# Two graph layers: edge sums, adjacency products, layer norms, GELU and MLP

A Trainium2 kernel in raw Bass, and a series of changes to it. Each change is traced through the code, then its result is given.

The kernel takes edges in `NG` groups of 512: one-hot matmuls sum edge features into `aggT` and count source and target pairs in `A16`, while `u1` products, transposes and pieces of `A16` times `Hh` and `Hl` fill spare tensor-engine time. Layer one then runs block by block over `NT` = 10 node blocks: `map_agg`, GELU, two normalisations and a transpose, split over the tensor, scalar, vector and pool engines in loops with fixed lags. A second adjacency product and an MLP finish the work. Buffers are placed by hand, PSUM banks are shared between phases, and all ordering between engines comes from counting semaphores. A folded sum of adjacency counts above `COUNT_MAX` takes an extra correction branch.

## The inputs

The reference program's inputs, by name, type and shape:

~~~text
x: float32 [1250, 512]
src: int32 [40000]
dst: int32 [40000]
edge_attr_512: float32 [40000, 512]
L0_gnn_Wm: float32 [512, 512]
L0_gnn_bm: float32 [512]
L0_gnn_Wu: float32 [512, 1024]
L0_gnn_bu: float32 [512]
L0_gnn_gamma: float32 [512]
L0_gnn_beta: float32 [512]
L1_gnn_W1: float32 [512, 1024]
L1_gnn_b1: float32 [1024]
L1_gnn_W2: float32 [1024, 512]
L1_gnn_b2: float32 [512]
L1_gnn_eps: float32 [1]
~~~

## The kernel

This version passes the check below. Parts that the changes do not touch are left out, as marked.

~~~python
from contextlib import ExitStack
import concourse.bass as bass
from concourse import mybir
F32 = mybir.dt.float32
F32R = mybir.dt.float32r
BF16 = mybir.dt.bfloat16
I32 = mybir.dt.int32
U16 = mybir.dt.uint16
ALU = mybir.AluOpType
ACT = mybir.ActivationFunctionType
AX = mybir.AxisListType
P = 128
SUB = 4
SLOTS = 4
HOTS = 3
SUM_HOTS = 3
TURNS = 2
W = 22
QUAD = 32
EPS = 1e-5
COUNT_MAX = 4096
PREP_SPANS = 4
PREP_KEYS = 11
PREP_OFFS = 15
PREP_ALL = 17
def gnn_kernel(nc, x, src, dst, edge, Wm, bm, Wu, bu, gamma, beta, W1, b1, W2, b2, eps, out):
    N, D = x.shape
    E = edge.shape[0]
    HID = W1.shape[1]
    NT = -(-N // P)
    NP = NT * P
    TAIL = N - (NT - 1) * P
    FC = D // P
    KC = HID // P
    GE = SUB * P
    NG = -(-E // GE)
    ETAIL = E - (NG - 1) * GE
    GP = NG + 1
    HB = NT
    KW = HB * W
    AW = NP + W
    SWD = NP + QUAD
    QS = [(0, 512), (512, 512), (1024, 256)]
    NQ = len(QS)
    XW = 256
    NX = NP // XW
    WU_ORDER = list(range(FC, 2 * FC)) + list(range(FC))
    assert ETAIL % 2 == 0 and ETAIL <= GE // 2 and D == GE and FC == 4 and sum(n for _, n in QS) == NP
    assert len(QS) == 3 and QS[2][1] * 2 == 512 and KW <= 256 and NT == 10
    EAGER = FC - 1
    MOMENTS = 7
    COUNTED = [min(NG, (4 * (n + 1) + 2) // 3) for n in range(NG)]
    COUNTS = [list(range(COUNTED[n - 1] if n else 0, COUNTED[n])) for n in range(NG)]
    FULL = COUNTED.index(NG)
    H0_AT = list(range(2, 2 + NT))
    T_AT = [4, 5, 6] + list(range(9, 9 + 6 * (NT - 3), 6))
    QUARTERS = [n for n in range(7, FULL) if len(COUNTS[n]) == 1 or (n % 6 == 0 and 6 < n < 48)]
    U_AT = [QUARTERS[b * FC:(b + 1) * FC] for b in range(NT)]
    HH_AT = [FULL + b for b in range(NT)]
    ASIDE = {n: ("product", EAGER + n) for n in range(FC + 1 - EAGER)}
    ASIDE |= {T_AT[b]: ("transpose", b) for b in range(NT)} | {U_AT[b][0]: ("u1", b) for b in range(NT)}
    ASIDE_ORDER = [("product", k) for k in range(EAGER)] + [ASIDE[n] for n in sorted(ASIDE)]
    ASIDE_BANK = {what: 6 + n % 2 for n, what in enumerate(ASIDE_ORDER)}
    GEN_AT = U_AT[4][FC - 1]
    SMALL_AT = 16
    assert len(ASIDE) == FC + 1 - EAGER + 2 * NT and len(QUARTERS) == FC * NT and QUARTERS[-1] < FULL and GEN_AT + 1 == U_AT[5][0]
    assert all(T_AT[b] + 2 <= U_AT[b][0] for b in range(NT)) and GEN_AT not in ASIDE
    EARLY = FULL + 1
    FOLD_AT = [EARLY] + list(range(EARLY, EARLY + HB - 2))
    CONV_AT = FULL + 1
    PIECE_AT = FULL + 2
    DEG_AT = FOLD_AT[-1] + 3
    OUT_AT = PIECE_AT + NT
    BIAS_AT = [n for n in range(DEG_AT - 2, DEG_AT + NT - 1) if n != OUT_AT]
    HAS_AT = [min(OUT_AT + 1 + b, NG - (NT - b + 1) // 2) for b in range(NT)]
    PIECES = [(q, c) for q in range(NQ) for c in range(NT)]
    IN_LOOP = NG - PIECE_AT
    assert IN_LOOP <= 2 * NT and HAS_AT[-1] < NG and DEG_AT < OUT_AT and len(FOLD_AT) == HB - 1
    assert len(BIAS_AT) == NT and all(BIAS_AT[b] <= HAS_AT[b] for b in range(NT))
    DEG_BANK = 2
    CHUNK_BANK = [0, 1, 4, 5]
    at = [-(-nc.sbuf_base // 64) * 64]
    def place(name, shape, dt, offset=None):
        size = mybir.dt.size(dt)
        for n in shape[1:]:
            size *= n
        if offset is None:
            offset = at[0]
            at[0] += -(-size // 32) * 32
        return nc.alloc_sbuf_tensor_at(name, shape, dt, offset=offset), offset
# ... lines 91 to 97 left out
    CT, _ = place("CT", [P, FC, D], F32)
# ... lines 99 to 106 left out
    TB = 3
    xt = [place(f"xt{i}", [P, D], F32, w1_at + i * 2048)[0] for i in range(TB)]
    PAIRS = -(-NG // 2)
# ... lines 110 to 118 left out
    AR, _ = place("AR", [P, NT, NP], F32R, stream_at)
# ... lines 120 to 174 left out
    ve2, _ = place("ve2", [P, NT], F32)
    rs, _ = place("rs", [P, NT], F32)
    rs2, _ = place("rs2", [P, NT], F32)
    rs0, _ = place("rs0", [P, NT], F32)
    nb0, _ = place("nb0", [P, NT], F32)
    nb, _ = place("nb", [P, NT], F32)
    degs, _ = place("degs", [P, NT], F32)
    rdeg, _ = place("rdeg", [P, NT], F32)
    has, _ = place("has", [P, NT], F32)
    assert at[0] <= nc.sbuf_usable_end, at[0] - nc.sbuf_usable_end
    ctx = ExitStack()
    with ctx:
        ps = ctx.enter_context(nc.psum_tensor("ps", [P, 8, 512], F32))
        def sem(name):
            return ctx.enter_context(nc.semaphore(name))
# ... lines 190 to 280 left out
        w2_in = sem("w2_in")
        wm_in = sem("wm_in")
        wu1_in = sem("wu1_in")
        wu2_in = [sem(f"wu2_in{half}") for half in range(2)]
        wuT_done = sem("wuT_done")
        wuT_mm = sem("wuT_mm")
        x1_aggr = sem("x1_aggr")
        x1_ready = sem("x1_ready")
        x1_stats = sem("x1_stats")
        x_in = sem("x_in")
        xb_ready = sem("xb_ready")
        y_done = sem("y_done")
        y_mm = sem("y_mm")
        ea_in = [sem(f"ea_in{s}") for s in range(SLOTS)]
        xt_in = [sem(f"xt_in{i}") for i in range(TB)]
# ... lines 296 to 298 left out
        TP = ETAIL // 2
        GEN = NG * (1 + HB)
        @block.sync
        def _(sp):
# ... lines 303 to 346 left out
            def load_x(b):
                if b >= TB:
                    sp.wait_ge(x1_ready, b - TB + 1)
                rows = P if b < NT - 1 else TAIL
                sp.dma_start(xt[b % TB][0:rows, :], x[b * P:b * P + rows, :]).then_inc(xt_in[b % TB], 16)
            for b in range(NT):
                load_x(b)
            sp.wait_ge(x1_ready, NT)
            sp.wait_ge(c_mm, NT)
            sp.dma_start(W1s[:], W1.rearrange("(f p) h -> p f h", p=P)).then_inc(w1_in, 16)
# ... lines 357 to 365 left out
        def _(pool):
            nc.gpsimd.memset(dst_i[:], NP - 1).then_inc(pads_set, 1)
            nc.gpsimd.memset(src_i[:], 0).then_inc(pads_set, 1)
            nc.gpsimd.iota(iotaF[:], [[1, P]], base=0, channel_multiplier=0, allow_small_or_imprecise_dtypes=True).then_inc(consts, 1)
            nc.gpsimd.iota(pid[:], [[1, 1]], base=0, channel_multiplier=1, allow_small_or_imprecise_dtypes=True).then_inc(consts, 1)
            nc.gpsimd.memset(mhalf[:], -0.5).then_inc(consts, 1)
            nc.gpsimd.memset(onesF[:], 1.0).then_inc(consts, 1)
            nc.gpsimd.memset(offs[:], 0).then_inc(consts, 1)
            nc.gpsimd.memset(X[:, NT - 1, :], 0.0).then_inc(pads_set, 1)
            nc.gpsimd.iota(iotaP[:], [[1, 256], [0, 2]], base=0, channel_multiplier=0, allow_small_or_imprecise_dtypes=True).then_inc(consts, 1)
            pool.wait_ge(bm_in, 16)
            nc.gpsimd.tensor_copy(bmB[:], bmC[:].rearrange("p (m a) -> p m a", a=1).broadcast_to([P, FC, P])).then_inc(bmB_done, 1)
            pool.wait_ge(consts, 3)
            pool.wait_ge(ve_ready, 1)
            nc.gpsimd.tensor_tensor(rs0[:], ve[:], mhalf[:], ALU.pow).then_inc(rs_ready, 1)
            def add_sums_of(n):
                _, loaded = nc.values_load_multi_w_load_instructions(
                    offrow[0:1, n * 4:n * 4 + 2].bitcast(I32), engines=(mybir.EngineType.Pool,), min_val=0, max_val=(NP << 16) - 1,
                    skip_runtime_bounds_check_because="a pair of least indices of nodes")
                for half, first in enumerate((loaded[0] & 0xFFFF, loaded[0] >> 16)):
                    first = nc.s_assert_within(first, 0, NP - 1, skip_runtime_bounds_check_because="each is the least of indices of nodes")
                    cols = aggT[:, :, bass.ds(first, W)]
                    if half == 0:
                        pool.wait_ge(turned_out, n + 1)
                    if n > 0 or half > 0:
                        pool.wait_ge(early_step, n * 2 + half)
                    sums = turned_sums[n % TURNS][:].rearrange("p (f q) -> p f q", f=FC)[:, :, half * QUAD:half * QUAD + W]
                    nc.gpsimd.tensor_tensor(cols, sums, cols, ALU.add).then_inc(early_step, 1)
            pool.wait_ge(offs_in, 16)
            pool.wait_ge(sums_zero, 1)
            for n in range(EARLY):
                add_sums_of(n)
            for k in range(NT + 1):
                if k < NT:
                    pool.wait_ge(ve1_ready, k + 1)
                    nc.gpsimd.tensor_tensor(rs[:, k:k + 1], ve[:, k:k + 1], mhalf[:, 0:1], ALU.pow).then_inc(rs1_ready, 1)
                if k > 0:
                    b = k - 1
                    pool.wait_ge(ve2_ready, b + 1)
                    nc.gpsimd.tensor_tensor(rs2[:, b:b + 1], ve2[:, b:b + 1], mhalf[:, 0:1], ALU.pow).then_inc(rs2_ready, 1)
            pool.wait_ge(h1_ready, NT)
            pool.wait_ge(split1, NT)
            with pool.Fori(0, NT) as b:
                t = U[:, bass.ds(b, 1), :]
                nc.gpsimd.tensor_tensor(t, t, b2B[:].rearrange("p (a d) -> p a d", a=1), ALU.add).then_inc(res_step, 1)
                pool.wait_ge(res_step, b * 3 + 1)
                nc.gpsimd.tensor_tensor(t, t, Hh[:, bass.ds(b, 1), :].bitcast(F32), ALU.add).then_inc(res_step, 1)
                pool.wait_ge(res_step, b * 3 + 2)
                nc.gpsimd.tensor_tensor(t, t, Hl[:, bass.ds(b, 1), :].bitcast(F32), ALU.add).then_inc(res_step, 1)
        @block.scalar
        def _(act):
# ... lines 417 to 419 left out
            def wuT(n):
                k = WU_ORDER[n]
                act.wait_ge(wuT_mm, n + 1)
                nc.scalar.copy(Wu1T[:, k, :] if k < FC else Wu2T[:, k - FC, :], ps[:, 6 + n % 2, :]).then_inc(wuT_done, 1)
            def product_out(k):
                act.wait_ge(ct_mm, k + 1)
                nc.scalar.copy(CT[:, k, :], ps[:, ASIDE_BANK["product", k], :]).then_inc(ct_done, 1)
            def zero_counts(first, last):
                words = A16[:, first:last, :].bitcast(F32)
                nc.scalar.activation(words, iotaF[:, 0:1].rearrange("p (a b) -> p a b", a=1).broadcast_to(list(words.shape)), ACT.Copy,
                                     scale=0.0).then_inc(counts_zero, 1)
# ... lines 431 to 437 left out
            def packed_copy(n):
                act.wait_ge(sums_done, n + 1)
                if n >= TURNS:
                    act.wait_ge(turned, n - TURNS + 1)
                nc.scalar.copy(packed_sums[n % TURNS][:], ps[:, n % 2, 0:D // 2]).then_inc(packed_out, 1)
            def turned_copy(n):
                act.wait_ge(turned, n + 1)
                if n >= TURNS:
                    act.wait_ge(early_step, (n - TURNS + 1) * 2)
                nc.scalar.copy(turned_sums[n % TURNS][:], ps[:, 2 + n % 2, 0:D // 2]).then_inc(turned_out, 1)
            def h0(b):
                if b == 0:
                    act.wait_ge(nb_ready, 1)
                nc.scalar.activation(X[:, b, :], X[:, b, :], ACT.Relu, bias=nb0[:, b:b + 1], scale=rs0[:, b:b + 1]).then_inc(h0_ready, 1)
            def transposed_h0(b):
                act.wait_ge(hT_mm, b + 1)
                nc.scalar.copy(U[:, b, :], ps[:, ASIDE_BANK["transpose", b], :]).then_inc(hT_done, 1)
            def u1_out(b):
                act.wait_ge(u1_mm, b + 1)
                nc.scalar.copy(U[:, b, :], ps[:, ASIDE_BANK["u1", b], :]).then_inc(u1_done, 1)
            def high_h0(b):
                act.wait_ge(h0_ready, b + 1)
                nc.scalar.copy(Hh[:, b, :], X[:, b, :]).then_inc(hi0_ready, 1)
            def piece_conv(i):
# ... lines 462 to 464 left out
                if q == 1:
                    act.wait_ge(piece_mm, c + 1)
                if q == 2:
                    act.wait_ge(piece_mm, 2 * NT)
                start, cols = QS[q]
                nc.scalar.copy((ARd if q == 2 else ARc)[:, c, :], A16[:, c, start:start + cols]).then_inc(piece_ready, 1)
            product_out(0)
            nc.scalar.activation(aggT[:], iotaF[:, 0:1].rearrange("p (a b) -> p a b", a=1).broadcast_to([P, FC, SWD]), ACT.Copy, scale=0.0).then_inc(sums_zero, 1)
            for k in range(1, EAGER):
                product_out(k)
            for n in range(NG):
                for b in range(NT):
                    if U_AT[b][FC - 1] == n - 1:
                        u1_out(b)
                if n < EARLY:
                    packed_copy(n)
                if 0 < n <= EARLY:
                    turned_copy(n - 1)
                if n - 1 in ASIDE:
                    kind, k = ASIDE[n - 1]
# ... lines 485 to 495 left out
            act.wait_ge(small_in, 32)
            nc.scalar.activation(eps1[:], epsC[:], ACT.Copy, bias=1.0).then_inc(eps_ready, 1)
            act.wait_ge(eps_ready, 1)
            nc.scalar.activation(warm[:], onesF[:], ACT.Gelu).then_inc(eps_ready, 1)
# ... lines 500 to 502 left out
            large = act.value_load(most1[0:1, 0:1], min_val=0, max_val=E + P)
            act.wait_ge(sum_step, 2 * (NG - EARLY))
            act.wait_ge(piece_mm, 2 * NT)
            with act.If(large > COUNT_MAX):
                for c in range(NT):
                    ins = nc.scalar.copy(AR[:, c, :], A16[:, c, 0:NP])
                ins.then_inc(extra_conv, 1)
                act.wait_ge(extra_add, NX * NT)
            def full_conv(c):
                nc.scalar.copy(AR[:, c, :], A16[:, c, 0:NP]).then_inc(conv, 1)
            def h0_again(b):
                act.wait_ge(xt_in[b % TB], 16 * (b // TB + 1))
                if b >= TB:
                    act.wait_ge(o_sum, b - TB + 1)
                nc.scalar.activation(h0t[b % TB][:], xt[b % TB][:], ACT.Relu, bias=nb0[:, b:b + 1], scale=rs0[:, b:b + 1]).then_inc(h0t_ready, 1)
            def gelu(b):
                act.wait_ge(t_ready, b + 1)
                nc.scalar.activation(tt[b % TB][:], tt[b % TB][:], ACT.Gelu).then_inc(g_ready, 1)
            def h1(b):
                act.wait_ge(nb2_ready, b + 1)
                act.wait_ge(piece_mm, 2 * NT + b + 1)
                nc.scalar.activation(X[:, b, :], U[:, b, :], ACT.Relu, bias=nb[:, b:b + 1], scale=rs2[:, b:b + 1]).then_inc(h1_ready, 1)
            def h1_high(b):
                act.wait_ge(h1_ready, b + 1)
                nc.scalar.copy(Hh[:, b, :], X[:, b, :]).then_inc(hi1_ready, 1)
            def h1T(b):
                act.wait_ge(h1T_mm, b + 1)
                act.wait_ge(c_mm, b + 1)
                nc.scalar.activation(aggT[:, :, b * P:(b + 1) * P], ps[:, 6 + b % 2, :].rearrange("p (f n) -> p f n", f=FC),
                                     ACT.Copy, scale=eps1[:, 0:1]).then_inc(h1T_done, 1)
            act.wait_ge(eps_ready, 2)
            full_conv(0)
            h0_again(0)
            full_conv(1)
            for k in range(NT + 4):
                if k + 2 < NT:
                    full_conv(k + 2)
                for work, lag in ((gelu, 0), (h1, 3), (h1_high, 3), (h1T, 3)):
                    if 0 <= k - lag < NT:
                        work(k - lag)
                    if work is gelu and k + 1 < NT:
                        h0_again(k + 1)
            act.wait_ge(rst_mm, 4)
            def hidden(start, cols, n):
                for k in range(KC):
                    act.wait_ge(hid_mm, n * KC + k + 1)
                    nc.scalar.activation(hid[:, k, bass.ds(start, cols)], ps[:, CHUNK_BANK[k % 4], 0:cols], ACT.Relu,
                                         bias=b1C[:, k:k + 1]).then_inc(hid_done, 1)
            with act.Fori(0, NQ - 1) as q:
                hidden(q * 512, 512, q)
            hidden(QS[-1][0], N - QS[-1][0], NQ - 1)
        @block.vector
        def _(dve):
            V = nc.vector
            count = [0]
            def step(ins):
                count[0] += 1
                ins.then_inc(prep, 1)
                dve.wait_ge(prep, count[0])
            V.memset(ps[:, 0:2, 0:256], 0.0).then_inc(banks_zero, 1)
            dve.wait_ge(consts, 2)
            V.tensor_scalar(ident[:], iotaF[:], pid[:, 0:1], None, ALU.is_equal).then_inc(ident_ready, 1)
            dve.wait_ge(idx_in, 64)
            G = slice(0, NG)
            def halves(t):
                return t[G, :].rearrange("g (h p) -> g h p", h=2)
# ... lines 569 to 609 left out
            def key_hots(p):
                pair_hots(p, oneK, KW, "key", hotK_ready)
            def source_hots(p):
                pair_hots(p, oneS, P, "lo", hotS_ready)
# ... lines 614 to 626 left out
            def turn_blocks(n):
                dve.wait_ge(sums_done, n + 1)
                if n < TURNS + EARLY:
                    dve.wait_ge(early_step, (n - TURNS + 1) * 2)
                else:
                    dve.wait_ge(sum_step, (n - TURNS + 1 - EARLY) * 2)
                V.transpose(turned_sums[n % TURNS][:], ps[:, n % 2, 0:D // 2]).then_inc(blocks_turned, 1)
            def add_sums_of(n, half, first):
                cols = aggT[:, :, bass.ds(first, W)]
                if half == 0:
                    dve.wait_ge(blocks_turned, n + 1 - EARLY)
                if n == EARLY and half == 0:
                    dve.wait_ge(early_step, 2 * EARLY)
                else:
                    dve.wait_ge(sum_step, (n - EARLY) * 2 + half)
                sums = turned_sums[n % TURNS][:].rearrange("p (h k w) -> p h k w", h=2, w=QUAD)[:, half, :, 0:W]
                V.tensor_tensor(cols, sums, cols, ALU.add).then_inc(sum_step, 1)
            def bias_out():
                dve.wait_ge(ct_mm, FC + 1)
                V.tensor_copy(cbB[:], ps[:, ASIDE_BANK["product", FC], :]).then_inc(cb_done, 1)
            def add_bias(b):
                if b == 0:
                    dve.wait_ge(bu_in, 16)
                    dve.wait_ge(u1_done, NT)
                V.tensor_tensor(U[:, b, :], U[:, b, :], buB[:], ALU.add).then_inc(bu_added, 1)
            def low_h0(b):
                dve.wait_ge(hi0_ready, b + 1)
                dve.wait_ge(hT_mm, b + 1)
                V.tensor_tensor(Hl[:, b, :], X[:, b, :], Hh[:, b, :].bitcast(F32), ALU.subtract).then_inc(low0_ready, 1)
            def fold(c):
# ... lines 657 to 662 left out
                before = A16[:, 0, 0:NP] if c == 1 else acc[:]
                V.tensor_tensor(Dsum[:] if c == HB - 1 else acc[:], before, here, ALU.add).then_inc(fold_step, 1)
            def degrees():
                dve.wait_ge(deg_mm, 1)
                V.tensor_reduce(most1_f[0:1, 0:1], ps[0:1, DEG_BANK, 256:256 + P], AX.X, ALU.max).then_inc(most_ready, 1)
                dve.wait_ge(most_ready, 1)
                V.tensor_copy(most1[0:1, 0:1], most1_f[0:1, 0:1]).then_inc(most_ready, 1)
                V.tensor_scalar(degs[:], ps[:, DEG_BANK, 384:384 + NT], 1.0, None, ALU.max).then_inc(deg_step, 1)
                V.tensor_scalar(has[:], ps[:, DEG_BANK, 384:384 + NT], 1.0, None, ALU.min).then_inc(deg_step, 1)
                dve.wait_ge(deg_step, 2)
# ... lines 673 to 679 left out
            def piece_out(q, f):
                start, cols = QS[q]
                part = aggT[:, f, start:start + cols]
                V.tensor_tensor(part, ps[:, 4 + f, 0:cols], part, ALU.add).then_inc(agg_done, 1)
# ... lines 684 to 694 left out
            def x_moments(first, last):
                for b in range(first, last):
                    V.bn_stats(stats[:, b, :], X[:, b, :]).then_inc(ln0, 1)
# ... lines 698 to 711 left out
            for n in range(NG):
# ... lines 713 to 753 left out
                if n == FOLD_AT[-1] + 1:
                    dve.wait_ge(fold_step, HB - 1)
                    V.tensor_reduce(most[:], Dsum[:], AX.X, ALU.max).then_inc(fold_step, 1)
                if n == DEG_AT:
                    degrees()
# ... lines 759 to 764 left out
                if n == GEN_AT:
                    dve.wait_ge(add_step, COUNTED[n] * 2)
                    uncovered = dve.value_load(nunc[0:1, 0:1], min_val=0, max_val=2 * E)
                    with dve.If(uncovered > 0):
                        dve.wait_ge(early_step, n * 2)
                        V.tensor_scalar(valid[G, :], dst_f[G, :], 1.0, None, ALU.add).then_inc(gen_prep, 1)
                        V.memset(idxT["hit"][:], 0.0).then_inc(gen_out, 1)
                        dve.wait_ge(gen_prep, 1)
                        V.tensor_tensor(big[G, :], valid[G, :], big[G, :], ALU.mult).then_inc(gen_prep, 1)
                        dve.wait_ge(gen_prep, 2)
                        V.tensor_scalar(big[G, :], big[G, :], 1.0, None, ALU.subtract).then_inc(gen_prep, 1)
                        for q, name in enumerate(("hi", "dE")):
                            dve.wait_ge(gen_turned, q + 1)
# ... lines 778 to 782 left out
                        with dve.Fori(0, NT) as b:
# ... lines 784 to 792 left out
                            with dve.Fori(0, HB) as h:
                                V.tensor_scalar(idxT["hit"][:, :, 0:NG], idxT["hi"][:, :, 0:NG], 0.0, None, ALU.is_equal).then_inc(gen_step, 1)
                                with dve.Fori(0, NG) as g:
                                    dve.wait_ge(gen_step, b * (2 * HB + 2) + h * 2 + 1)
# ... lines 797 to 805 left out
                                    dve.wait_ge(gen_add, b * GEN + NG + h * NG + g + 1)
                                V.tensor_scalar(idxT["hi"][:, :, 0:NG], idxT["hi"][:, :, 0:NG], -1.0, None, ALU.add).then_inc(gen_step, 1)
                                dve.wait_ge(gen_step, b * (2 * HB + 2) + h * 2 + 2)
                            V.tensor_scalar(idxT["hi"][:, :, 0:NG], idxT["hi"][:, :, 0:NG], float(HB), None, ALU.add).then_inc(gen_step, 1)
                            V.tensor_scalar(idxT["dE"][:, :, 0:NG], idxT["dE"][:, :, 0:NG], float(-P), None, ALU.add).then_inc(gen_step, 1)
                            dve.wait_ge(gen_step, (b + 1) * (2 * HB + 2))
                        V.nop()
            turn_blocks(NG - 1)
            sum_first = offsets(NG - 1)
            for half in range(2):
                add_sums_of(NG - 1, half, sum_first[half])
            dve.wait_ge(sum_step, (NG - EARLY) * 2)
            dve.wait_ge(piece_mm, 2 * NT)
            for f in range(FC):
                piece_out(1, f)
            dve.wait_ge(agg_done, 2 * FC)
            def extra(layer):
                done = layer * NX * NT
                with dve.Fori(0, NX) as q:
                    with dve.Fori(0, NT) as c:
                        cols = bass.ds(q * XW, XW)
                        V.tensor_tensor(rest[:, 0:XW].rearrange("p (a n) -> p a n", a=1), A16[:, bass.ds(c, 1), cols],
                                        AR[:, bass.ds(c, 1), cols].bitcast(F32), ALU.subtract)
                        for n, t in enumerate((Hh, Hl)):
                            last = V.tensor_copy(parts[:, n:n + 1, :], t[:, bass.ds(c, 1), :].bitcast(F32))
                        last.then_inc(extra_ready, 1)
                        dve.wait_ge(extra_mm, q * NT + c + (done + 1))
                        for f in range(FC):
                            part = aggT[:, f, cols]
                            last = V.tensor_tensor(part, ps[:, CHUNK_BANK[f], 0:XW], part, ALU.add)
                        last.then_inc(extra_add, 1)
                        dve.wait_ge(extra_add, q * NT + c + (done + 1))
            dve.wait_ge(most_ready, 2)
            large = dve.value_load(most1[0:1, 0:1], min_val=0, max_val=E + P)
            with dve.If(large > COUNT_MAX):
                dve.wait_ge(extra_conv, 1)
                extra(0)
            def packed(first):
                return ps[:, first:first + 2, :].rearrange("p k (g n) -> p (k g) n", g=2)
            def add_sums(products, start):
                part = aggT[:, :, start:start + products.shape[-1]]
                return V.tensor_tensor(part, products, part, ALU.add)
            def update(b):
                dve.wait_ge(c_mm, b + 1)
                V.scalar_tensor_tensor(tt[b % TB][:], ps[:, 2 + b % 2, :], rdeg[:, b:b + 1], U[:, b, :], ALU.mult, ALU.add).then_inc(t_ready, 1)
            def add_h0(b):
                dve.wait_ge(g_ready, b + 1)
                dve.wait_ge(h0t_ready, b + 1)
                V.tensor_tensor(tt[b % TB][:], tt[b % TB][:], h0t[b % TB][:], ALU.add).then_inc(o_sum, 1)
            def o_moments(b):
                dve.wait_ge(o_sum, b + 1)
                V.bn_stats(stats[:, b, :], tt[b % TB][:]).then_inc(o_stats, 1)
            def o_moments2(b):
                dve.wait_ge(o_stats, b + 1)
                V.bn_aggr(mv[:, b, :], stats[:, b, :]).then_inc(o_aggr, 1)
            def o_variance(b):
                dve.wait_ge(o_aggr, b + 1)
                V.tensor_scalar(ve[:, b:b + 1], mv[:, b, 1:2], EPS, None, ALU.add).then_inc(ve1_ready, 1)
            def center(b):
                dve.wait_ge(o_aggr, b + 1)
                V.scalar_tensor_tensor(tt[b % TB][:], tt[b % TB][:], mv[:, b, 0:1], gammaB[:], ALU.subtract, ALU.mult).then_inc(centered, 1)
            def add_beta(b):
                dve.wait_ge(h0t_ready, b + 1)
                V.tensor_tensor(xt[b % TB][:], xt[b % TB][:], betaB[:], ALU.add).then_inc(xb_ready, 1)
            def add_x(b):
                dve.wait_ge(centered, b + 1)
                dve.wait_ge(rs1_ready, b + 1)
                dve.wait_ge(xb_ready, b + 1)
                V.scalar_tensor_tensor(U[:, b, :], tt[b % TB][:], rs[:, b:b + 1], xt[b % TB][:], ALU.mult, ALU.add).then_inc(x1_ready, 1)
            def x1_moments(b):
                dve.wait_ge(x1_ready, b + 1)
                V.bn_stats(stats[:, b, :], U[:, b, :]).then_inc(x1_stats, 1)
            def x1_moments2(b):
                dve.wait_ge(x1_stats, b + 1)
                V.bn_aggr(mv2[:, b, :], stats[:, b, :]).then_inc(x1_aggr, 1)
            def x1_variance(b):
                dve.wait_ge(x1_aggr, b + 1)
                V.tensor_scalar(ve2[:, b:b + 1], mv2[:, b, 1:2], EPS, None, ALU.add).then_inc(ve2_ready, 1)
            def shift(b):
                dve.wait_ge(rs2_ready, b + 1)
                V.scalar_tensor_tensor(nb[:, b:b + 1], mv2[:, b, 0:1], -1.0, rs2[:, b:b + 1], ALU.mult, ALU.mult).then_inc(nb2_ready, 1)
            def low_h1(b):
                dve.wait_ge(hi1_ready, b + 1)
                dve.wait_ge(h1T_mm, b + 1)
                V.tensor_tensor(Hl[:, b, :], X[:, b, :], Hh[:, b, :].bitcast(F32), ALU.subtract).then_inc(split1, 1)
            dve.wait_ge(late_in, 48)
            dve.wait_ge(deg_step, 3 + NT)
            STEPS = [(update, 0), (center, 2), (add_h0, 1), (add_x, 2), (o_moments, 1), (shift, 3), (x1_moments, 2), (add_beta, 1), (o_moments2, 1),
                     (x1_moments2, 2), (o_variance, 1), (x1_variance, 2), (low_h1, 4)]
            for k in range(NT + 5):
                if k == 5:
                    dve.wait_ge(piece_mm, 3 * NT)
                    add_sums(packed(0), QS[2][0]).then_inc(agg_done, 1)
                for work, lag in STEPS:
                    if 0 <= k - lag < NT:
                        work(k - lag)
            dve.wait_ge(h1T_done, NT)
            for n, (products, start) in enumerate(((None, 0), (packed(2), QS[1][0]), (packed(6), QS[1][0] + 256), (packed(2), QS[2][0]))):
                dve.wait_ge(rst_mm, n + 1)
                if n == 0:
                    for f in (0, 2):
                        part = aggT[:, f:f + 2, 0:512]
                        last = V.tensor_tensor(part, ps[:, CHUNK_BANK[f]:CHUNK_BANK[f] + 2, :], part, ALU.add)
                    last.then_inc(rst_done, 1)
                    continue
                add_sums(products, start).then_inc(rst_done, 1)
            dve.wait_ge(rst_done, 4)
            with dve.If(large > COUNT_MAX):
# ... lines 914 to 921 left out
        def _(pe):
            T = nc.tensor
            pe.wait_ge(ident_ready, 1)
            def transpose_wu(n):
                k = WU_ORDER[n]
                for o in range(FC):
                    last = T.transpose(ps[:, 6 + n % 2, o * P:(o + 1) * P], WuN[:, o, k * P:(k + 1) * P], ident[:])
                last.then_inc(wuT_mm, 1)
# ... lines 930 to 946 left out
            def transpose_indices(mine, to, ready):
                for j in range(SUB):
                    cols = slice((j // 2) * (GE // 2) + j % 2, (j // 2 + 1) * (GE // 2), 2)
                    last = T.transpose(ps[:, to, j * GP:j * GP + NG], mine[0:NG, cols], ident[0:NG, 0:NG])
                last.then_inc(ready, 1)
# ... lines 952 to 961 left out
            pe.wait_ge(banks_zero, 1)
            def sums(n):
                s, h = n % SLOTS, n % SUM_HOTS
                pe.wait_ge(hotD_ready, n + 1)
                pe.wait_ge(ea_in[s], 16 * (n // SLOTS + 1))
                if 2 <= n < EARLY + 2:
                    pe.wait_ge(packed_out, n - 1)
                elif n >= 2:
                    pe.wait_ge(blocks_turned, n - 1 - EARLY)
                if n < EARLY:
                    for j in range(2):
                        for g in range(2):
                            for q in range(2):
                                rows = (q * 2 + g) * QUAD
                                data = ea[s][:, g * 2 + j, :].rearrange("p (c q d) -> p q c d", c=2, q=2)[:, q]
                                to = ps[rows:rows + W, n % 2, 0:256]
                                last = T.matmul(to.rearrange("p (c d) -> p c d", c=2), oneD[h][:, g * 2 + j, :], data,
                                                start=j == 0, stop=j == 1)
                else:
                    for g in range(2):
                        for j in range(2):
                            data = ea[s][:, g * 2 + j, :].rearrange("p (k q e) -> p q k e", k=FC, q=FC)
                            for q in range(FC):
                                to = ps[q * QUAD:q * QUAD + W, n % 2, g * P:(g + 1) * P]
                                last = T.matmul(to.rearrange("p (k e) -> p k e", k=FC), oneD[h][:, g * 2 + j, :], data[:, q],
                                                start=j == 0, stop=j == 1)
                last.then_inc(sums_done, 1)
            def counts(m):
                sources, keys = [t[m // 2 % HOTS][:, m % 2] for t in (oneS, oneK)]
                pe.wait_ge(hotK_ready, m // 2 + 1)
                pe.wait_ge(hotS_ready, m // 2 + 1)
                if m >= 2:
                    pe.wait_ge(add_step, (m - 1) * 2)
                for j in range(SUB):
                    last = T.matmul(ps[:, 4 + m % 2, (j // 2) * KW:(j // 2 + 1) * KW], sources[:, j // 2, :, j % 2], keys[:, j // 2, :, j % 2],
                                    start=j % 2 == 0, stop=j % 2 == 1)
                last.then_inc(counts_done, 1)
            def turn(n):
                pe.wait_ge(packed_out, n + 1)
                if n >= 2:
                    pe.wait_ge(turned_out, n - 1)
                for c in range(2):
                    last = T.transpose(ps[:, 2 + n % 2, c * P:(c + 1) * P], packed_sums[n % TURNS][:, c * P:(c + 1) * P], ident[:])
                last.then_inc(turned, 1)
            def degree_products():
                pe.wait_ge(fold_step, HB)
                T.transpose(ps[0:1, DEG_BANK, 256:256 + P], most[:], ident[:])
                for d in range(NT):
                    last = T.matmul(ps[:, DEG_BANK, 384 + d:385 + d], Dsum[:, d * P:(d + 1) * P], onesF[:, 0:1], start=True, stop=True)
                last.then_inc(deg_mm, 1)
            def transpose_h0(b):
                pe.wait_ge(h0_ready, b + 1)
                for f in range(FC):
                    last = T.transpose(ps[:, ASIDE_BANK["transpose", b], f * P:(f + 1) * P], X[:, b, f * P:(f + 1) * P], ident[:])
                last.then_inc(hT_mm, 1)
            def u1(b, f):
                pe.wait_ge(hT_done, b + 1)
                quarter = T.matmul(ps[:, ASIDE_BANK["u1", b], :], U[:, b, f * P:(f + 1) * P], Wu1T[:, f, :], start=f == 0, stop=f == FC - 1)
                if f == FC - 1:
                    quarter.then_inc(u1_mm, 1)
# ... lines 1022 to 1040 left out
                    u1(k, 0)
            def bank(chunk, f, cols):
                if chunk == "A":
                    return ps[:, CHUNK_BANK[f], 0:cols]
                first = {"B": 2, "C": 6, "E": 2, "D": 0}[chunk]
                return ps[:, first + f // 2, (f % 2) * 256:(f % 2) * 256 + cols]
            NODES = {"A": QS[0], "D": QS[2], "E": QS[2], "B": (QS[1][0], 256), "C": (QS[1][0] + 256, 256)}
            def piece(i):
                q, c = PIECES[i]
                if c == 0 and q == 0:
                    for what in ASIDE_ORDER[-2:]:
                        bank_free(what)
                if q == 0:
                    pe.wait_ge(low0_ready, c + 1)
                if c == 0 and q == 2:
                    pe.wait_ge(sum_step, 2 * (NG - EARLY))
                pe.wait_ge(piece_ready, i + 1)
                start, cols = QS[q]
                for f in range(FC):
                    rows = slice(f * P, (f + 1) * P)
                    if c == 0 and q == 0 and f < 2:
                        pe.wait_ge(add_step, 2 * NG)
                    if c == 0 and q == 1:
                        pe.wait_ge(agg_done, f + 1)
                    to = bank("D", f, cols) if q == 2 else ps[:, 4 + f, 0:cols]
                    here = (ARd if q == 2 else ARc)[:, c, :]
                    T.matmul(to, Hh[:, c, rows], here, start=c == 0 and (q < 2 or f % 2 == 0), stop=False)
                    last = T.matmul(to, Hl[:, c, rows], here, start=False, stop=c == NT - 1 and (q < 2 or f % 2 == 1))
                last.then_inc(piece_mm, 1)
            for n in range(NG):
                sums(n)
                if 0 < n <= EARLY:
                    turn(n - 1)
                if n == DEG_AT - 1:
                    degree_products()
                for m in COUNTS[n]:
                    counts(m)
                for b in range(NT):
                    for f in range(1, FC):
                        if U_AT[b][f] == n:
                            u1(b, f)
                if n in ASIDE:
# ... lines 1083 to 1102 left out
                            with pe.Fori(0, HB * NG) as g:
                                pe.wait_ge(gen_hot, b * GEN + NG + g + 1)
                                for j in range(SUB):
                                    last = T.matmul(ps[:, 7, 0:P], genS[:, j, :], genK[:, j, :], start=j == 0, stop=j == SUB - 1)
                                last.then_inc(gen_mm, 1)
                        pe.wait_ge(gen_add, NT * GEN)
                if n >= PIECE_AT:
                    piece(n - PIECE_AT)
            for i in range(IN_LOOP, 2 * NT):
                piece(i)
            def extra(layer):
                done = layer * NX * NT
                with pe.Fori(0, NX) as q:
                    with pe.Fori(0, NT) as c:
                        pe.wait_ge(extra_ready, q * NT + c + (done + 1))
                        for f in range(FC):
                            to, rows = ps[:, CHUNK_BANK[f], 0:XW], slice(f * P, (f + 1) * P)
                            T.matmul(to, parts[:, 0, rows], rest[:, 0:XW], start=True, stop=False)
                            last = T.matmul(to, parts[:, 1, rows], rest[:, 0:XW], start=False, stop=True)
                        last.then_inc(extra_mm, 1)
                        pe.wait_ge(extra_add, q * NT + c + (done + 1))
            pe.wait_ge(most_ready, 2)
            large = pe.value_load(most1[0:1, 0:1], min_val=0, max_val=E + P)
            with pe.If(large > COUNT_MAX):
                pe.wait_ge(sum_step, 2 * (NG - EARLY))
                pe.wait_ge(agg_done, 2 * FC)
                extra(0)
            def times_A(b, chunk):
# ... lines 1131 to 1138 left out
            def transpose_h1(b):
                pe.wait_ge(h1_ready, b + 1)
                if b >= 2:
                    pe.wait_ge(h1T_done, b - 1)
                for f in range(FC):
                    last = T.transpose(ps[:, 6 + b % 2, f * P:(f + 1) * P], X[:, b, f * P:(f + 1) * P], ident[:])
                last.then_inc(h1T_mm, 1)
            def map_agg(b):
                if b == 0:
                    pe.wait_ge(agg_done, FC)
                    pe.wait_ge(deg_step, 2)
                    pe.wait_ge(sum_step, 2 * (NG - EARLY))
                if b == 4:
                    pe.wait_ge(agg_done, 2 * FC)
                if b == 8:
                    pe.wait_ge(agg_done, 2 * FC + 1)
                if b >= 2:
                    pe.wait_ge(t_ready, b - 1)
                for f in range(FC):
                    last = T.matmul(ps[:, 2 + b % 2, :], aggT[:, f, b * P:(b + 1) * P], CT[:, f, :], start=f == 0, stop=f == FC - 1)
                last.then_inc(c_mm, 1)
            late_pieces = list(range(2 * NT, 3 * NT))
            def late(count):
                for _ in range(count):
                    piece(late_pieces.pop(0))
            for b in range(5):
                map_agg(b)
                late((0, 0, 2, 3, 3)[b])
            for b in range(5, NT):
                map_agg(b)
                if b == 5:
                    late(2)
                    assert not late_pieces
                transpose_h1(b - 5)
                if b == 6:
                    pe.wait_ge(agg_done, 2 * FC + 1)
                if b > 5:
                    times_A(b - 6, "A")
            pe.wait_ge(t_ready, NT)
# ... lines 1178 to 1201 left out
            def hidden(start, cols, n):
                for k in range(KC):
                    pe.wait_ge(hid_done, n * KC + k + 1)
                    for f in range(FC):
                        last = T.matmul(ps[:, CHUNK_BANK[k % 4], 0:cols], W1s[:, f, k * P:(k + 1) * P], aggT[:, f, bass.ds(start, cols)],
                                        start=f == 0, stop=f == FC - 1)
                    last.then_inc(hid_mm, 1)
# ... lines 1209 to 1221 left out
_INS = ['x', 'src', 'dst', 'edge_attr_512', 'L0_gnn_Wm', 'L0_gnn_bm', 'L0_gnn_Wu', 'L0_gnn_bu', 'L0_gnn_gamma',
        'L0_gnn_beta', 'L1_gnn_W1', 'L1_gnn_b1', 'L1_gnn_W2', 'L1_gnn_b2', 'L1_gnn_eps']
_OUTS = [((1250, 512), 'float32')]
def kernel(**inputs):
# ... lines 1226 to 1231 left out
    for name in _INS:
        a = _np.ascontiguousarray(inputs[name])
        arrays[f"in_{name}_dram"] = a
        args.append(nc.dram_tensor(f"in_{name}_dram", a.shape, _mybir.dt.from_np(a.dtype), kind="ExternalInput").ap())
    for i, (shape, dtype) in enumerate(_OUTS):
        dt = _mybir.dt.from_np(_np.dtype(dtype))
        args.append(nc.dram_tensor(f"out_{i}_dram", shape, dt, kind="ExternalOutput").ap())
# ... lines 1239 to 1242 left out
~~~

## The check

Each version is built for the chip and then run in the instruction-level simulator with its race detector on. The run must end, and the outputs must be finite and agree with the reference within bounds. A version can fail by a data race (a PSUM bank conflict among them), a semaphore race, a deadlock, NaN or inf, wrong values, a read of memory that it has not written, or a refusal by the build. The simulator fills memory that was never written with NaN and refuses most reads of bytes that still belong to an earlier tile.

## Change 1, to the kernel above

~~~diff
--- before.py
+++ after.py
@@ -78,6 +78,7 @@
     assert IN_LOOP <= 2 * NT and HAS_AT[-1] < NG and DEG_AT < OUT_AT and len(FOLD_AT) == HB - 1
     assert len(BIAS_AT) == NT and all(BIAS_AT[b] <= HAS_AT[b] for b in range(NT))
     DEG_BANK = 2
+    CONV_AHEAD = 4
     CHUNK_BANK = [0, 1, 4, 5]
     at = [-(-nc.sbuf_base // 64) * 64]
     def place(name, shape, dt, offset=None):
@@ -178,7 +179,8 @@
     rs0, _ = place("rs0", [P, NT], F32)
     nb0, _ = place("nb0", [P, NT], F32)
     nb, _ = place("nb", [P, NT], F32)
-    degs, _ = place("degs", [P, NT], F32)
+    degs, degs_at = place("degs", [P, NT], F32)
+    x1_sum, _ = place("x1_sum", [P, NT], F32, degs_at)
     rdeg, _ = place("rdeg", [P, NT], F32)
     has, _ = place("has", [P, NT], F32)
     assert at[0] <= nc.sbuf_usable_end, at[0] - nc.sbuf_usable_end
@@ -1063,7 +1065,7 @@
                     if c == 0 and q == 1:
                         pe.wait_ge(agg_done, f + 1)
                     to = bank("D", f, cols) if q == 2 else ps[:, 4 + f, 0:cols]
-                    here = (ARd if q == 2 else ARc)[:, c, :]
+                    here = (ARd if q == 2 else ARc)[:, c, 0:cols]
                     T.matmul(to, Hh[:, c, rows], here, start=c == 0 and (q < 2 or f % 2 == 0), stop=False)
                     last = T.matmul(to, Hl[:, c, rows], here, start=False, stop=c == NT - 1 and (q < 2 or f % 2 == 1))
                 last.then_inc(piece_mm, 1)
@@ -1163,12 +1165,9 @@
                     piece(late_pieces.pop(0))
             for b in range(5):
                 map_agg(b)
-                late((0, 0, 2, 3, 3)[b])
+                late((0, 5, 0, 5, 0)[b])
             for b in range(5, NT):
                 map_agg(b)
-                if b == 5:
-                    late(2)
-                    assert not late_pieces
                 transpose_h1(b - 5)
                 if b == 6:
                     pe.wait_ge(agg_done, 2 * FC + 1)
~~~

The change adds `CONV_AHEAD`, places `x1_sum` at the offset of `degs`, slices the moving operand in `piece` to `0:cols`, and issues the late pieces as five after `map_agg(1)` and five after `map_agg(3)`. Two things are to be checked: whether `0:cols` covers every column of `ARc` and `ARd` a piece needs, and whether all `NT` late pieces issue without a circular wait on `piece_ready` or `t_ready`.

`piece_conv` copies `A16[:, c, start:start + cols]` onto `(ARd if q == 2 else ARc)[:, c, :]`, so a row of `ARc` is 512 wide and a row of `ARd` 256 wide, the values of `cols` in `QS`. The slice `0:cols` is therefore the whole row, and it matches the width of `to`.

`late` now pops 5 + 5 = 10 = `NT` entries. For `q == 2`, `piece_conv` waits `act.wait_ge(piece_mm, 2 * NT)`, and the tensor engine issues those 20 pieces before `map_agg(0)`, so no late conversion needs a late piece. `map_agg(2)` and `map_agg(3)` wait for `t_ready` 1 and 2, given by `update(0)` and `update(1)`, which need `c_mm` 1 and 2. `map_agg(0)` and `map_agg(1)`, which give those counts, precede all ten late pieces.

The vector engine asks `piece_mm` for 30 at `k == 5`. By then it needed only `update(4)`, `low_h1(0)` and earlier steps; the transpose for `low_h1(0)` follows `map_agg(5)`, which needs `t_ready` 4 from step 3. All ten pieces stand before `map_agg(4)`, so the count arrives. `x1_sum` and `CONV_AHEAD` only name an offset and a number here.

Verdict: it passes the check.

Result: the version passed the check.

## Change 2, on top of change 1

~~~diff
--- before.py
+++ after.py
@@ -42,6 +42,7 @@
     SWD = NP + QUAD
     QS = [(0, 512), (512, 512), (1024, 256)]
     NQ = len(QS)
+    LAST = N - QS[-1][0]
     XW = 256
     NX = NP // XW
     WU_ORDER = list(range(FC, 2 * FC)) + list(range(FC))
@@ -286,9 +287,9 @@
         wu2_in = [sem(f"wu2_in{half}") for half in range(2)]
         wuT_done = sem("wuT_done")
         wuT_mm = sem("wuT_mm")
-        x1_aggr = sem("x1_aggr")
+        x1_mean = sem("x1_mean")
         x1_ready = sem("x1_ready")
-        x1_stats = sem("x1_stats")
+        x1_square = sem("x1_square")
         x_in = sem("x_in")
         xb_ready = sem("xb_ready")
         y_done = sem("y_done")
@@ -397,14 +398,14 @@
             pool.wait_ge(sums_zero, 1)
             for n in range(EARLY):
                 add_sums_of(n)
-            for k in range(NT + 1):
+            for k in range(NT + 2):
+                if k >= 2:
+                    b = k - 2
+                    pool.wait_ge(ve2_ready, b + 1)
+                    nc.gpsimd.tensor_tensor(rs2[:, b:b + 1], ve2[:, b:b + 1], mhalf[:, 0:1], ALU.pow).then_inc(rs2_ready, 1)
                 if k < NT:
                     pool.wait_ge(ve1_ready, k + 1)
                     nc.gpsimd.tensor_tensor(rs[:, k:k + 1], ve[:, k:k + 1], mhalf[:, 0:1], ALU.pow).then_inc(rs1_ready, 1)
-                if k > 0:
-                    b = k - 1
-                    pool.wait_ge(ve2_ready, b + 1)
-                    nc.gpsimd.tensor_tensor(rs2[:, b:b + 1], ve2[:, b:b + 1], mhalf[:, 0:1], ALU.pow).then_inc(rs2_ready, 1)
             pool.wait_ge(h1_ready, NT)
             pool.wait_ge(split1, NT)
             with pool.Fori(0, NT) as b:
@@ -520,9 +521,13 @@
             def gelu(b):
                 act.wait_ge(t_ready, b + 1)
                 nc.scalar.activation(tt[b % TB][:], tt[b % TB][:], ACT.Gelu).then_inc(g_ready, 1)
+            def x1_squares(b):
+                act.wait_ge(x1_mean, b + 1)
+                act.wait_ge(piece_mm, 2 * NT + b + 1)
+                nc.scalar.activation(X[:, b, :], U[:, b, :], ACT.Square, bias=mv2[:, b, 0:1], accum_out=mv2[:, b, 1:2]).then_inc(x1_square, 1)
             def h1(b):
                 act.wait_ge(nb2_ready, b + 1)
-                act.wait_ge(piece_mm, 2 * NT + b + 1)
+                act.wait_ge(x1_square, b + 1)
                 nc.scalar.activation(X[:, b, :], U[:, b, :], ACT.Relu, bias=nb[:, b:b + 1], scale=rs2[:, b:b + 1]).then_inc(h1_ready, 1)
             def h1_high(b):
                 act.wait_ge(h1_ready, b + 1)
@@ -535,11 +540,12 @@
             act.wait_ge(eps_ready, 2)
             full_conv(0)
             h0_again(0)
-            full_conv(1)
+            for c in range(1, CONV_AHEAD):
+                full_conv(c)
             for k in range(NT + 4):
-                if k + 2 < NT:
-                    full_conv(k + 2)
-                for work, lag in ((gelu, 0), (h1, 3), (h1_high, 3), (h1T, 3)):
+                if k >= 2 and k - 2 + CONV_AHEAD < NT:
+                    full_conv(k - 2 + CONV_AHEAD)
+                for work, lag in ((gelu, 0), (x1_squares, 2), (h1, 3), (h1_high, 3), (h1T, 3)):
                     if 0 <= k - lag < NT:
                         work(k - lag)
                     if work is gelu and k + 1 < NT:
@@ -873,36 +879,34 @@
                 dve.wait_ge(centered, b + 1)
                 dve.wait_ge(rs1_ready, b + 1)
                 dve.wait_ge(xb_ready, b + 1)
-                V.scalar_tensor_tensor(U[:, b, :], tt[b % TB][:], rs[:, b:b + 1], xt[b % TB][:], ALU.mult, ALU.add).then_inc(x1_ready, 1)
+                V.scalar_tensor_tensor(U[:, b, :], tt[b % TB][:], rs[:, b:b + 1], xt[b % TB][:], ALU.mult, ALU.add,
+                                       accum_out=x1_sum[:, b:b + 1]).then_inc(x1_ready, 1)
             def x1_moments(b):
                 dve.wait_ge(x1_ready, b + 1)
-                V.bn_stats(stats[:, b, :], U[:, b, :]).then_inc(x1_stats, 1)
-            def x1_moments2(b):
-                dve.wait_ge(x1_stats, b + 1)
-                V.bn_aggr(mv2[:, b, :], stats[:, b, :]).then_inc(x1_aggr, 1)
+                V.tensor_scalar(mv2[:, b, 0:1], x1_sum[:, b:b + 1], -1.0 / D, None, ALU.mult).then_inc(x1_mean, 1)
             def x1_variance(b):
-                dve.wait_ge(x1_aggr, b + 1)
-                V.tensor_scalar(ve2[:, b:b + 1], mv2[:, b, 1:2], EPS, None, ALU.add).then_inc(ve2_ready, 1)
+                dve.wait_ge(x1_square, b + 1)
+                V.tensor_scalar(ve2[:, b:b + 1], mv2[:, b, 1:2], 1.0 / D, EPS, ALU.mult, ALU.add).then_inc(ve2_ready, 1)
             def shift(b):
                 dve.wait_ge(rs2_ready, b + 1)
-                V.scalar_tensor_tensor(nb[:, b:b + 1], mv2[:, b, 0:1], -1.0, rs2[:, b:b + 1], ALU.mult, ALU.mult).then_inc(nb2_ready, 1)
+                V.tensor_tensor(nb[:, b:b + 1], mv2[:, b, 0:1], rs2[:, b:b + 1], ALU.mult).then_inc(nb2_ready, 1)
             def low_h1(b):
                 dve.wait_ge(hi1_ready, b + 1)
                 dve.wait_ge(h1T_mm, b + 1)
                 V.tensor_tensor(Hl[:, b, :], X[:, b, :], Hh[:, b, :].bitcast(F32), ALU.subtract).then_inc(split1, 1)
             dve.wait_ge(late_in, 48)
             dve.wait_ge(deg_step, 3 + NT)
-            STEPS = [(update, 0), (center, 2), (add_h0, 1), (add_x, 2), (o_moments, 1), (shift, 3), (x1_moments, 2), (add_beta, 1), (o_moments2, 1),
-                     (x1_moments2, 2), (o_variance, 1), (x1_variance, 2), (low_h1, 4)]
+            STEPS = [(x1_variance, 3), (update, 0), (center, 2), (add_h0, 1), (add_x, 2), (o_moments, 1), (x1_moments, 2), (shift, 3), (add_beta, 1),
+                     (o_moments2, 1), (o_variance, 1), (low_h1, 4)]
             for k in range(NT + 5):
                 if k == 5:
                     dve.wait_ge(piece_mm, 3 * NT)
-                    add_sums(packed(0), QS[2][0]).then_inc(agg_done, 1)
+                    add_sums(packed(0)[:, :, 0:LAST], QS[2][0]).then_inc(agg_done, 1)
                 for work, lag in STEPS:
                     if 0 <= k - lag < NT:
                         work(k - lag)
             dve.wait_ge(h1T_done, NT)
-            for n, (products, start) in enumerate(((None, 0), (packed(2), QS[1][0]), (packed(6), QS[1][0] + 256), (packed(2), QS[2][0]))):
+            for n, (products, start) in enumerate(((None, 0), (packed(2), QS[1][0]), (packed(6), QS[1][0] + 256), (packed(2)[:, :, 0:LAST], QS[2][0]))):
                 dve.wait_ge(rst_mm, n + 1)
                 if n == 0:
                     for f in (0, 2):
~~~

The change derives the second normalisation's mean and variance from `accum_out` sums, using a scalar-engine `x1_squares`, reorders steps and conversions around it, and trims the last chunk's additions to `LAST` columns. Two things are to be checked: whether the waits on `x1_mean`, `x1_square`, `ve2_ready` and `rs2_ready` form no cycle, and whether `x1_squares` writes `X[:, b, :]` only after its earlier readers finish.

At vector step k, `x1_variance(k - 3)` comes first and needs `x1_squares(k - 3)`, which the scalar engine issues in its step k - 1 after `x1_moments(k - 3)` of vector step k - 1. The pool then computes `rs2` for block k - 3 in its step k - 1, ahead of `rs` for block k - 1. Its preceding `rs` for block k - 2 needs `o_variance(k - 2)`, again vector step k - 1. `shift(k - 3)` follows later in vector step k and feeds `h1(k - 3)` in scalar step k. Every wait points to an earlier step or an earlier place in the same step, so no cycle forms.

`x1_squares` waits for `piece_mm` of `2 * NT + b + 1`, at least 21. The pieces with `q == 0` wait for `low0_ready` up to 10, and `low_h0` waits for `hi0_ready` and `hT_mm`. The scalar copy, the transpose and the subtraction that read `X` are thus finished. `h1` inherits this through `x1_square`.

`x1_moments` stores minus the mean, so `x1_squares` takes it as a bias and `shift` needs no further sign.

The trimmed additions cover columns 1024 to 1249. `map_agg(9)` still reads columns 1250 to 1279, but into partitions 98 to 127 of block 9, which stand for no node. Columns 1024 to 1249 are the ones the final `hidden` call uses.

Verdict: it passes the check.

Result: the version passed the check.

## Change 3, on top of change 2

~~~diff
--- before.py
+++ after.py
@@ -1050,7 +1050,7 @@
                     return ps[:, CHUNK_BANK[f], 0:cols]
                 first = {"B": 2, "C": 6, "E": 2, "D": 0}[chunk]
                 return ps[:, first + f // 2, (f % 2) * 256:(f % 2) * 256 + cols]
-            NODES = {"A": QS[0], "D": QS[2], "E": QS[2], "B": (QS[1][0], 256), "C": (QS[1][0] + 256, 256)}
+            NODES = {"A": QS[0], "D": (QS[2][0], LAST), "E": (QS[2][0], LAST), "B": (QS[1][0], 256), "C": (QS[1][0] + 256, 256)}
             def piece(i):
                 q, c = PIECES[i]
                 if c == 0 and q == 0:
@@ -1061,7 +1061,7 @@
                 if c == 0 and q == 2:
                     pe.wait_ge(sum_step, 2 * (NG - EARLY))
                 pe.wait_ge(piece_ready, i + 1)
-                start, cols = QS[q]
+                start, cols = NODES["D"] if q == 2 else QS[q]
                 for f in range(FC):
                     rows = slice(f * P, (f + 1) * P)
                     if c == 0 and q == 0 and f < 2:
~~~

The change narrows the entries `D` and `E` of `NODES` to `LAST` columns and makes `piece` take its start and width from `NODES["D"]` when `q == 2`. Two things are to be checked: whether every reader of the `D` and `E` banks stays within the `LAST` columns written per block, and whether the columns of `aggT` from `N` to `NP` need nothing from the dropped products.

`LAST` is 1250 - 1024 = 226. `bank("D", f, cols)` starts block f at column `(f % 2) * 256` of bank `f // 2`, so a piece now writes columns 0 to 225 or 256 to 481. Its moving operand `ARd[:, c, 0:cols]` narrows to 226 with it, and the widths agree. The reader is `packed(0)[:, :, 0:LAST]`, four blocks at a stride of 256 cut to 226 columns. `E` is read as `packed(2)[:, :, 0:LAST]`. Neither touches a column past 225 of a block.

The `start` on even f clears the written-bits of the whole bank, as the Trainium skill's PSUM page states, so the odd block's first product still overwrites at the narrower width.

In the version it starts from, `add_sums` already stops at column 1249 of `aggT`. Columns 1250 to 1279 keep the zeros of the `sums_zero` fill plus edge sums, and are identical with and without the dropped products. `map_agg(9)` reads them into partitions 98 to 127, which stand for no node of the 1250-row output.

Verdict: it passes the check.

Result: the version passed the check.

## Change 4, on top of change 2

~~~diff
--- before.py
+++ after.py
@@ -78,6 +78,9 @@
     IN_LOOP = NG - PIECE_AT
     assert IN_LOOP <= 2 * NT and HAS_AT[-1] < NG and DEG_AT < OUT_AT and len(FOLD_AT) == HB - 1
     assert len(BIAS_AT) == NT and all(BIAS_AT[b] <= HAS_AT[b] for b in range(NT))
+    PAIRS_FROM = PIECE_AT + 4
+    PAIRED = [[n] for n in range(PAIRS_FROM)] + [[n for n in (k, k + 1) if n < NG] for k in range(PAIRS_FROM, NG, 2)]
+    assert PAIRS_FROM > max(EARLY, GEN_AT) and [OUT_AT, OUT_AT + 1] in PAIRED
     DEG_BANK = 2
     CONV_AHEAD = 4
     CHUNK_BANK = [0, 1, 4, 5]
@@ -540,16 +543,17 @@
             act.wait_ge(eps_ready, 2)
             full_conv(0)
             h0_again(0)
+            h0_again(1)
             for c in range(1, CONV_AHEAD):
                 full_conv(c)
             for k in range(NT + 4):
-                if k >= 2 and k - 2 + CONV_AHEAD < NT:
-                    full_conv(k - 2 + CONV_AHEAD)
-                for work, lag in ((gelu, 0), (x1_squares, 2), (h1, 3), (h1_high, 3), (h1T, 3)):
+                for work, lag in ((gelu, 0), (h0_again, 0), (x1_squares, 2), (h1, 3), (h1_high, 3), (h1T, 3)):
+                    if work is h0_again and k < 2:
+                        continue
                     if 0 <= k - lag < NT:
                         work(k - lag)
-                    if work is gelu and k + 1 < NT:
-                        h0_again(k + 1)
+                for c in range(CONV_AHEAD + 2 * k, min(CONV_AHEAD + 2 * k + 2, NT)):
+                    full_conv(c)
             act.wait_ge(rst_mm, 4)
             def hidden(start, cols, n):
                 for k in range(KC):
@@ -896,7 +900,7 @@
                 V.tensor_tensor(Hl[:, b, :], X[:, b, :], Hh[:, b, :].bitcast(F32), ALU.subtract).then_inc(split1, 1)
             dve.wait_ge(late_in, 48)
             dve.wait_ge(deg_step, 3 + NT)
-            STEPS = [(x1_variance, 3), (update, 0), (center, 2), (add_h0, 1), (add_x, 2), (o_moments, 1), (x1_moments, 2), (shift, 3), (add_beta, 1),
+            STEPS = [(update, 0), (center, 2), (x1_variance, 3), (add_h0, 1), (add_x, 2), (o_moments, 1), (x1_moments, 2), (shift, 3), (add_beta, 1),
                      (o_moments2, 1), (o_variance, 1), (low_h1, 4)]
             for k in range(NT + 5):
                 if k == 5:
@@ -1050,7 +1054,7 @@
                     return ps[:, CHUNK_BANK[f], 0:cols]
                 first = {"B": 2, "C": 6, "E": 2, "D": 0}[chunk]
                 return ps[:, first + f // 2, (f % 2) * 256:(f % 2) * 256 + cols]
-            NODES = {"A": QS[0], "D": QS[2], "E": QS[2], "B": (QS[1][0], 256), "C": (QS[1][0] + 256, 256)}
+            NODES = {"A": QS[0], "D": (QS[2][0], LAST), "E": (QS[2][0], LAST), "B": (QS[1][0], 256), "C": (QS[1][0] + 256, 256)}
             def piece(i):
                 q, c = PIECES[i]
                 if c == 0 and q == 0:
@@ -1061,7 +1065,7 @@
                 if c == 0 and q == 2:
                     pe.wait_ge(sum_step, 2 * (NG - EARLY))
                 pe.wait_ge(piece_ready, i + 1)
-                start, cols = QS[q]
+                start, cols = NODES["D"] if q == 2 else QS[q]
                 for f in range(FC):
                     rows = slice(f * P, (f + 1) * P)
                     if c == 0 and q == 0 and f < 2:
@@ -1073,12 +1077,15 @@
                     T.matmul(to, Hh[:, c, rows], here, start=c == 0 and (q < 2 or f % 2 == 0), stop=False)
                     last = T.matmul(to, Hl[:, c, rows], here, start=False, stop=c == NT - 1 and (q < 2 or f % 2 == 1))
                 last.then_inc(piece_mm, 1)
-            for n in range(NG):
-                sums(n)
-                if 0 < n <= EARLY:
-                    turn(n - 1)
-                if n == DEG_AT - 1:
+            for pair in PAIRED:
+                for n in pair:
+                    sums(n)
+                for n in pair:
+                    if 0 < n <= EARLY:
+                        turn(n - 1)
+                if DEG_AT - 1 in pair:
                     degree_products()
+                n = pair[0]
                 for m in COUNTS[n]:
                     counts(m)
                 for b in range(NT):
@@ -1112,8 +1119,9 @@
                                     last = T.matmul(ps[:, 7, 0:P], genS[:, j, :], genK[:, j, :], start=j == 0, stop=j == SUB - 1)
                                 last.then_inc(gen_mm, 1)
                         pe.wait_ge(gen_add, NT * GEN)
-                if n >= PIECE_AT:
-                    piece(n - PIECE_AT)
+                for n in pair:
+                    if n >= PIECE_AT:
+                        piece(n - PIECE_AT)
             for i in range(IN_LOOP, 2 * NT):
                 piece(i)
             def extra(layer):
@@ -1169,7 +1177,7 @@
                     piece(late_pieces.pop(0))
             for b in range(5):
                 map_agg(b)
-                late((0, 5, 0, 5, 0)[b])
+                late((0, 0, 3, 0, 4)[b])
             for b in range(5, NT):
                 map_agg(b)
                 transpose_h1(b - 5)
~~~

The change issues the tensor engine's later groups in pairs, reorders `h0_again`, `full_conv` and `x1_variance`, narrows `D` and `E` to `LAST`, and sets the late counts to `(0, 0, 3, 0, 4)`. Two things are to be checked: whether the waits in a pair's second `sums` can be met before that pair's pieces issue, and whether `piece_mm` reaches the `3 * NT` that the vector engine awaits.

`PAIRS_FROM` is `PIECE_AT + 4` = `EARLY + 5`. For a pair [k, k + 1], the second `sums` waits for `blocks_turned` of k - `EARLY`, which ends with `turn_blocks(k - 1)`. That transpose needs `sums_done` k and the additions up to group k - 3, all from groups before the pair. The pair's own pieces appear in none of these waits, so this place holds.

The loop and `range(IN_LOOP, 2 * NT)` issue 20 pieces. `late((0, 0, 3, 0, 4)[b])` adds seven, so `piece_mm` ends at 27 while three entries stay in `late_pieces`.

At `k == 5` the vector engine runs `dve.wait_ge(piece_mm, 3 * NT)`, which asks for 30. It has done `update(4)`, so `t_ready` is 5, `x1_ready` is 3 and `ve2_ready` is 2. The scalar engine's `gelu(5)` waits for `t_ready` 6, the pool for `ve2_ready` 3, and `load_x(6)` for `x1_ready` 4. The tensor engine at `b == 6` waits for `agg_done` 9, which the vector engine adds only after its blocked wait. No remaining instruction adds to `piece_mm`, so the kernel deadlocks.

Verdict: it deadlocks.

Result: the version deadlocked.

~~~text
DeadlockException: Deadlock detected!
simulate(): machine quiescent with 22 timeline(s) still parked — deadlock:
  core 0 I-1635: parked on SemWait { wait: SyncWait { sync_type: semaphore, id: 188, ant_name: Some("ve2_ready"), wait_mode: sem_ge_imm, wait_value: Some(3), wait_reg: None }, receive_overhead_ns: 35 }
  core 0 I-1637: parked on DeviceAcquire { device: Engine { engine: Pool, component: WAIT_STAGE }, role: OTHER, parts: DeviceParts { mask: 65535, mode: 0 } }
  core 0 I-1639: parked on DeviceAcquire { device: Engine { engine: Pool, component: WAIT_STAGE }, role: OTHER, parts: DeviceParts { mask: 65535, mode: 0 } }
  core 0 I-1641: parked on DeviceAcquire { device: Engine { engine: Pool, component: WAIT_STAGE }, role: OTHER, parts: DeviceParts { mask: 65535, mode: 0 } }
[cut]
~~~
